# Set-up phase reworked: weight loads split over two DMA queues, scale search and weight splitting reordered, one PSUM bank per cross-partition sum

A Trainium2 kernel in raw Bass, reviewed for correctness before it was run.

## The reference

~~~python
import numpy as np
import jax
import jax.numpy as jnp
def _softmax(x, axis=-1):
    return jax.nn.softmax(x, axis=axis)
def _gelu(x):
    return jax.nn.gelu(x, approximate=True)
def _silu(x):
    return jax.nn.silu(x)
def _sigmoid(x):
    return jax.nn.sigmoid(x)
def _layernorm(x, axis=-1, eps=1e-05):
    m = jnp.mean(x, axis=axis, keepdims=True)
    v = jnp.var(x, axis=axis, keepdims=True)
    return (x - m) / jnp.sqrt(v + eps)
def _scatter_add(tgt, idx, src, axis=0):
    return tgt.at[idx].add(src)
def _segment_sum(src, seg, n):
    return jax.ops.segment_sum(src, seg, n)
kernel_name = 'mk_cond_resid_d1_seqx_r2_bba3f0'
def setup_inputs(seed: int=0):
    np.random.seed(seed)
    _w = jnp.asarray
    def _rec_inputs():
        import jax
        import jax.numpy as jnp
        _rk = jax.random.key(seed)
        x = -0.000125 + 0.9999 * jax.random.normal(jax.random.fold_in(_rk, 1), (16, 512, 512), jnp.float32)
        _lenS = 512 - jax.random.randint(jax.random.fold_in(_rk, 7), (16,), 0, max(1, 512 // 4) + 1, jnp.int32)
        _lenS2 = 512 - jax.random.randint(jax.random.fold_in(_rk, 8), (16,), 0, max(1, 512 // 4) + 1, jnp.int32)
        cond_1024 = -0.00493535 + 1.00056 * jax.random.normal(jax.random.fold_in(_rk, 11), (16, 512), jnp.float32)
        return (x, cond_1024)
    x, cond_1024 = _rec_inputs()
    def _L0_cond_setup():
        import jax, jax.numpy as jnp
        import numpy as np
        import math
        N, T, D, H = (64, 256, 512, 512)
        key = jax.random.key(seed)
        k1, k2, k3, k4 = jax.random.split(key, 4)
        x = jax.random.normal(k1, (N, T, D), dtype=jnp.float32)
        h0 = jax.random.normal(k2, (N, H), dtype=jnp.float32)
        Wx = jax.random.normal(k3, (D, 4 * H), dtype=jnp.float32) / math.sqrt(D)
        Wh = jax.random.normal(k4, (H, 4 * H), dtype=jnp.float32) / math.sqrt(H)
        b = jnp.zeros((4 * H,), dtype=jnp.float32)
        return {'x': x, 'h0': h0, 'Wx': Wx, 'Wh': Wh, 'b': b}
    _L0_cond_all = _L0_cond_setup()
    _L0_cond_in = {k: v for k, v in _L0_cond_all.items() if k in ('Wx', 'Wh', 'b')}
    del _L0_cond_all
    return {'x': x, 'cond_1024': cond_1024, 'L0_cond_Wx': _L0_cond_in['Wx'], 'L0_cond_Wh': _L0_cond_in['Wh'], 'L0_cond_b': _L0_cond_in['b']}
def reference(x, cond_1024, L0_cond_Wx, L0_cond_Wh, L0_cond_b):
    import jax
    import jax.numpy as jnp
    def _L0_cond_ref(x, h0, Wx, Wh, b):
        import jax, jax.numpy as jnp
        import numpy as np
        import math
        N, T, D, H = (64, 256, 512, 512)
        Hdim = h0.shape[1]
        xW = jnp.einsum('ntd,dg->ntg', x, Wx) + b
        def step(carry, xw_t):
            prev_h, prev_c = carry
            a = xw_t + prev_h @ Wh
            i = jax.nn.sigmoid(a[:, :Hdim])
            f = jax.nn.sigmoid(a[:, Hdim:2 * Hdim])
            o = jax.nn.sigmoid(a[:, 2 * Hdim:3 * Hdim])
            g = jnp.tanh(a[:, 3 * Hdim:])
            next_c = f * prev_c + i * g
            next_h = o * jnp.tanh(next_c)
            return ((next_h, next_c), next_h)
        c0 = jnp.zeros_like(h0)
        _, hs = jax.lax.scan(step, (h0, c0), jnp.swapaxes(xW, 0, 1))
        return jnp.swapaxes(hs, 0, 1)
    x = x + _L0_cond_ref(x, cond_1024, L0_cond_Wx, L0_cond_Wh, L0_cond_b)
    return x
_drawn_inputs = setup_inputs
def setup_inputs(seed=0):
    import zlib
    import numpy as np
    out = dict(_drawn_inputs(seed))
    spreads = {'L0_cond_b': (0.0, 0.1)}
    factors = {}
    for name, (base, spread) in spreads.items():
        noise = np.random.default_rng([zlib.crc32(name.encode()), seed]).standard_normal(out[name].shape)
        drawn = base * np.exp(spread * noise) if base else spread * noise
        out[name] = jnp.asarray(drawn.astype(out[name].dtype))
    for name, factor in factors.items():
        out[name] = (out[name] * factor).astype(out[name].dtype)
    return out
~~~

## The kernel before

This version passed the check below.

~~~python
from contextlib import ExitStack
import concourse.bass as bass
from concourse import mybir
ALU = mybir.AluOpType
ACT = mybir.ActivationFunctionType
AX = mybir.AxisListType
F32 = mybir.dt.float32
F16 = mybir.dt.float16
I32 = mybir.dt.int32
TINY = 2.0 ** -60
G, Q, C, B = 4, 4, 4, 16
NG = 2
CHUNK = 16
QUARTER = 4
QUARTERS = CHUNK // QUARTER
GATE_ORDER = (3, 1, 0, 2)
def lstm_kernel(nc, x, h0, wx, wh, bias, out):
    P, T = out.shape[0], out.shape[1]
    F = C * B
    CHUNKS = T // CHUNK
    HALF = CHUNK // 2
    GL = 256
    assert P == 128 and T % CHUNK == 0 and CHUNKS >= 2 and x.shape[1] == T
    with ExitStack() as ctx:
        def sb(name, shape, dt):
            return ctx.enter_context(nc.sbuf_tensor(name, shape, dt))
        def psum(name, shape, dt):
            return ctx.enter_context(nc.psum_tensor(name, shape, dt))
        def sem(name):
            return ctx.enter_context(nc.semaphore(name))
        w32 = {k: sb(f"{k}32", [128, C, NG * Q, GL], F32) for k in ("wx", "wh")}
        w_high = {k: sb(f"{k}_high", [128, C, NG * Q, GL], F16) for k in ("wx", "wh")}
        w_low = {k: sb(f"{k}_low", [128, C, NG * Q, GL], F16) for k in ("wx", "wh")}
        b_rows = sb("b_rows", [128, NG, GL], F32)
        h0_feat = sb("h0_feat", [128, C, B], F32)
        ones = sb("ones", [128, 128], F32)
        w_tops = sb("w_tops", [128, 2, C], F32)
        tops = sb("tops", [128, 3], F32)
        bounds = sb("bounds", [128, 3], F32)
        exponents = sb("exponents", [128, 3], I32)
        scale_bits = sb("scale_bits", [128, 3], I32)
        inverse_bits = sb("inverse_bits", [128, 3], I32)
        wx_scale, wh_scale, h0_scale = (scale_bits[:, n:n + 1].bitcast(F32) for n in range(3))
        wx_inverse, wh_inverse = (inverse_bits[:, n:n + 1].bitcast(F32) for n in range(2))
        half_scale = sb("half_scale", [128, 2], F32)
        top_scale = sb("top_scale", [128, 1], F32)
        h0_cap = sb("h0_cap", [128, 1], F32)
        factors = sb("factors", [128, 4], F32)
        x_tops = sb("x_tops", [128, 4], F32)
        x_top = sb("x_top", [128, 1], F32)
        x_bound = sb("x_bound", [128, 1], F32)
        x_exponent = sb("x_exponent", [128, 1], I32)
        x_scale_bits = sb("x_scale_bits", [128, 1], I32)
        acc_scale = sb("acc_scale", [128, 1], F32)
        scales = [sb(f"scales{i}", [128, 4], F32) for i in range(2)]
        inverses = [sb(f"inverses{i}", [128, 4], I32) for i in range(2)]
        x_ring = [sb(f"x_ring{i}", [128, CHUNK, F], F32) for i in range(2)]
        x_halves = sb("x_halves", [128, CHUNK, C, 2, B], F16)
        out_ring = [sb(f"out_ring{i}", [128, HALF, F], F32) for i in range(2)]
        h_halves = [sb(f"h_halves{i}", [128, C, 3, B], F16) for i in range(2)]
        h_feat = [sb(f"h_feat{i}", [128, C, B], F32) for i in range(2)]
        turned = [sb(f"turned{n}", [128, 8, 2, B], F32) for n in range(NG)]
        preact = [sb(f"preact{n}", [128, 8, B], F32) for n in range(NG)]
        gates = [[sb(f"gates{p}{n}", [128, 5, 2 * B], F32) for n in range(NG)] for p in range(2)]
        products = [sb(f"products{n}", [128, 2, 2 * B], F32) for n in range(NG)]
        o_gate = [sb(f"o_gate{n}", [128, 2 * B], F32) for n in range(NG)]
        cell_tanh = [sb(f"cell_tanh{n}", [128, 2 * B], F32) for n in range(NG)]
        acc = [[psum(f"acc{p}{n}", [128, 512], F32) for n in range(NG)] for p in range(2)]
        sums = psum("sums", [128, 512], F32)
        w_loaded = {k: [sem(f"{k}_loaded{c}") for c in range(C)] for k in ("wx", "wh")}
        b_loaded = sem("b_loaded")
        h0_loaded = sem("h0_loaded")
        x_loaded = [sem(f"x_loaded{i}") for i in range(2)]
        out_free = [sem(f"out_free{i}") for i in range(2)]
        ones_ready = sem("ones_ready")
        zeroed = sem("zeroed")
        dve_setup = sem("dve_setup")
        tops_ready = sem("tops_ready")
        sums_ready = sem("sums_ready")
        wx_scale_ready = sem("wx_scale_ready")
        wh_scale_ready = sem("wh_scale_ready")
        wx_high_done = sem("wx_high_done")
        wh_high_done = sem("wh_high_done")
        wx_low_done = sem("wx_low_done")
        wh_low_done = sem("wh_low_done")
        b_ready = sem("b_ready")
        x_tops_done = sem("x_tops_done")
        x_top_ready = sem("x_top_ready")
        x_sum_ready = sem("x_sum_ready")
        x_scale_ready = sem("x_scale_ready")
        scale_step = sem("scale_step")
        x_high_ready = sem("x_high_ready")
        x_ready = sem("x_ready")
        acc_opened = sem("acc_opened")
        bias_placed = sem("bias_placed")
        acc_ready = sem("acc_ready")
        turned_ready = sem("turned_ready")
        preact_ready = sem("preact_ready")
        gates_ready = sem("gates_ready")
        products_ready = sem("products_ready")
        cell_ready = sem("cell_ready")
        cell_tanh_ready = sem("cell_tanh_ready")
        h_high_ready = sem("h_high_ready")
        h_feat_ready = sem("h_feat_ready")
        h_ready = sem("h_ready")
        out_ready = sem("out_ready")
        block = ctx.enter_context(nc.Block())
        @block.sync
        def _(sp):
            sp.dma_start(x_ring[0][:], x[:, 0:CHUNK, :]).then_inc(x_loaded[0], 16)
            for c in range(C):
                sp.dma_start(w32["wx"][:, c], wx[:, c]).then_inc(w_loaded["wx"][c], 16)
            sp.dma_start(x_ring[1][:], x[:, CHUNK:2 * CHUNK, :]).then_inc(x_loaded[1], 16)
            for chunk in range(CHUNKS):
                for half in range(2):
                    first = chunk * CHUNK + half * HALF
                    sp.wait_ge(out_ready, first + HALF)
                    sp.dma_start(out[:, first:first + HALF, :], out_ring[half][:]).then_inc(out_free[half], 16)
                if chunk + 2 < CHUNKS:
                    first = (chunk + 2) * CHUNK
                    sp.dma_start(x_ring[chunk % 2][:], x[:, first:first + CHUNK, :]).then_inc(x_loaded[chunk % 2], 16)
            for half in range(2):
                sp.wait_ge(out_free[half], 16 * CHUNKS + 1)
        @block.gpsimd
        def _(pool):
            pool.memset(ones[:], 1.0).then_inc(ones_ready, 1)
            for p in range(2):
                pool.memset(h_halves[p][:], 0.0).then_inc(zeroed, 1)
                for n in range(NG):
                    pool.memset(gates[p][n][:], 0.0).then_inc(zeroed, 1)
            for half in range(2):
                pool.memset(out_ring[half][:], 0.0).then_inc(out_free[half], 1)
        @block.scalar
        def _(act):
            act.dma_start(b_rows[:], bias).then_inc(b_loaded, 16)
            act.dma_start(h0_feat[:], h0).then_inc(h0_loaded, 16)
            for c in range(C):
                act.dma_start(w32["wh"][:, c], wh[:, c]).then_inc(w_loaded["wh"][c], 16)
            def high_of_w(k, n, c, done):
                act.activation(w_high[k][:, c, :, 0:64], w32[k][:, c, :, 0:64], ACT.Copy, scale=scale_bits[:, n:n + 1].bitcast(F32))
                act.activation(w_high[k][:, c, :, 64:GL], w32[k][:, c, :, 64:GL], ACT.Copy, scale=half_scale[:, n:n + 1])\
                    .then_inc(done, 1)
            act.wait_ge(wx_scale_ready, 1)
            for c in range(C):
                high_of_w("wx", 0, c, wx_high_done)
            act.wait_ge(wh_scale_ready, 1)
            for c in range(C):
                high_of_w("wh", 1, c, wh_high_done)
            def high_of_x(chunk, q):
                steps = slice(QUARTER * q, QUARTER * q + QUARTER)
                act.activation(x_halves[:, steps, :, 0, :], x_ring[chunk % 2][:, steps, :].rearrange("p t (c b) -> p t c b", b=B),
                               ACT.Copy, scale=scales[chunk % 2][:, 0:1]).then_inc(x_high_ready, 1)
            rescale = [act.alloc_register(f"rescale{p}") for p in range(2)]
            b_scale = [act.alloc_register(f"b_scale{p}") for p in range(2)]
            act.wait_ge(x_loaded[0], 16)
            act.wait_ge(x_scale_ready, 1)
            high_of_x(0, 0)
            high_of_x(0, 1)
            act.reg_load(rescale[0], inverses[0][0:1, 3:4])
            act.reg_load(b_scale[0], scales[0][0:1, 3:4].bitcast(I32))
            def place_bias(t):
                for n in range(NG):
                    act.activation(acc[t % 2][n][:, 0:GL], b_rows[:, n], ACT.Copy, scale=b_scale[t // CHUNK % 2])\
                        .then_inc(bias_placed, 1)
            act.wait_ge(b_ready, 1)
            act.wait_ge(acc_opened, 2 * NG)
            place_bias(0)
            for t in range(T):
                par = t % 2
                chunk, at = divmod(t, CHUNK)
                if t + 1 < T:
                    place_bias(t + 1)
                for n in range(NG):
                    act.wait_ge(preact_ready, NG * t + n + 1)
                    act.activation(gates[par][n][:, 1:5, :], preact[n][:].rearrange("p (g c) b -> p g (c b)", g=G), ACT.Tanh,
                                   scale=rescale[chunk % 2]).then_inc(gates_ready, 1)
                for n in range(NG):
                    act.wait_ge(cell_ready, NG * t + n + 1)
                    act.activation(cell_tanh[n][:], gates[1 - par][n][:, 0, :], ACT.Tanh, scale=0.5)\
                        .then_inc(cell_tanh_ready, 1)
                if at in (0, 1):
                    high_of_x(chunk, at + 2)
                if at in (13, 14) and chunk + 1 < CHUNKS:
                    if at == 13:
                        act.wait_ge(x_loaded[(chunk + 1) % 2], 16 * ((chunk + 1) // 2 + 1))
                        act.wait_ge(x_scale_ready, chunk + 2)
                    high_of_x(chunk + 1, at - 13)
                    if at == 14:
                        act.reg_load(rescale[(chunk + 1) % 2], inverses[(chunk + 1) % 2][0:1, 3:4])
                        act.reg_load(b_scale[(chunk + 1) % 2], scales[(chunk + 1) % 2][0:1, 3:4].bitcast(I32))
        @block.tensor
        def _(pe):
            pe.wait_ge(ones_ready, 1)
            pe.wait_ge(x_top_ready, 1)
            pe.matmul(sums[:, 8:9], ones[:], x_top[:], start=True, stop=True).then_inc(x_sum_ready, 1)
            pe.wait_ge(tops_ready, 1)
            pe.matmul(sums[:, 0:1], ones[:], tops[:, 0:1], start=True, stop=True).then_inc(sums_ready, 1)
            pe.wait_ge(tops_ready, 2)
            pe.matmul(sums[:, 1:3], ones[:], tops[:, 1:3], start=True, stop=True).then_inc(sums_ready, 1)
            def input_part(slot, par, n):
                for c in range(C):
                    for w in (w_high["wx"], w_low["wx"]):
                        for j in range(Q):
                            pe.matmul(acc[par][n][32 * j:32 * j + 32, 0:GL], x_halves[:, slot, c], w[:, c, n * Q + j],
                                      start=False, stop=False, skip_group_check=True)
            def recurrent_low(par, n, of):
                for c in of:
                    for j in range(Q):
                        pe.matmul(acc[par][n][32 * j:32 * j + 32, 0:GL], h_halves[1 - par][:, c, 0:2], w_low["wh"][:, c, n * Q + j],
                                  start=False, stop=False, skip_group_check=True)
            def recurrent_high(par, n, of):
                for c in of:
                    for j in range(Q):
                        last = pe.matmul(acc[par][n][32 * j:32 * j + 32, 0:GL], h_halves[1 - par][:, c, 1:3], w_high["wh"][:, c, n * Q + j],
                                         start=False, stop=c == C - 1, skip_group_check=True)
                return last
            pe.wait_ge(wx_low_done, C)
            pe.wait_ge(zeroed, 6)
            for p in range(2):
                for n in range(NG):
                    for j in range(Q):
                        opened = pe.matmul(acc[p][n][32 * j:32 * j + 32, 0:GL], h_halves[0][:, 0, 0:2], w_high["wx"][:, 0, j],
                                           start=True, stop=False, skip_group_check=True)
                    opened.then_inc(acc_opened, 1)
            pe.wait_ge(x_ready, 1)
            for n in range(NG):
                pe.wait_ge(bias_placed, n + 1)
                input_part(0, 0, n)
            pe.wait_ge(wh_low_done, C)
            for t in range(T):
                par = t % 2
                chunk, at = divmod(t, CHUNK)
                pe.wait_ge(h_high_ready, NG * t + 1)
                recurrent_low(par, 0, (0, 1))
                recurrent_low(par, 1, (0, 1))
                pe.wait_ge(h_ready, NG * t + 1)
                recurrent_high(par, 0, (0, 1))
                pe.wait_ge(h_high_ready, NG * t + 2)
                recurrent_low(par, 0, (2, 3))
                pe.wait_ge(h_ready, NG * t + 2)
                recurrent_high(par, 0, (2, 3)).then_inc(acc_ready, 1)
                recurrent_high(par, 1, (0, 1))
                recurrent_low(par, 1, (2, 3))
                recurrent_high(par, 1, (2, 3)).then_inc(acc_ready, 1)
                if at == 9 and chunk + 1 < CHUNKS:
                    pe.wait_ge(x_top_ready, chunk + 2)
                    pe.matmul(sums[:, 8:9], ones[:], x_top[:], start=True, stop=True).then_inc(x_sum_ready, 1)
                if t + 1 < T:
                    if (t + 1) % QUARTER == 0:
                        pe.wait_ge(x_ready, (t + 1) // QUARTER + 1)
                    for n in range(NG):
                        pe.wait_ge(bias_placed, NG * (t + 1) + n + 1)
                        input_part((t + 1) % CHUNK, 1 - par, n)
        @block.vector
        def _(dve):
            count = [0]
            def then(ins):
                count[0] += 1
                ins.then_inc(dve_setup, 1)
                dve.wait_ge(dve_setup, count[0])
            def search_w(k, n, c):
                dve.wait_ge(w_loaded[k][c], 16)
                dve.tensor_reduce(w_tops[:, n, c:c + 1], w32[k][:, c], AX.XY, ALU.max, apply_absolute_value=True)\
                    .then_inc(dve_setup, 1)
                count[0] += 1
            def scale_of(a, b):
                then(dve.tensor_scalar(bounds[:, a:b], sums[:, a:b], TINY, None, ALU.max))
                then(dve.tensor_scalar(exponents[:, a:b], bounds[:, a:b].bitcast(I32), 0x7F800000, None, ALU.bitwise_and))
                dve.tensor_scalar(scale_bits[:, a:b], exponents[:, a:b], -1.0, float((127 + 14 + 127) << 23), ALU.mult, ALU.add)
                then(dve.tensor_scalar(inverse_bits[:, a:b], exponents[:, a:b], float(-(14 << 23)), None, ALU.add))
            def low_of_w(k, n, c, high_done, done):
                dve.wait_ge(high_done, c + 1)
                dve.scalar_tensor_tensor(w_low[k][:, c, :, 0:64], w32[k][:, c, :, 0:64], scale_bits[:, n:n + 1].bitcast(F32),
                                         w_high[k][:, c, :, 0:64], ALU.mult, ALU.subtract)
                dve.scalar_tensor_tensor(w_low[k][:, c, :, 64:GL], w32[k][:, c, :, 64:GL], half_scale[:, n:n + 1],
                                         w_high[k][:, c, :, 64:GL], ALU.mult, ALU.subtract).then_inc(done, 1)
            dve.wait_ge(x_loaded[0], 16)
            dve.tensor_reduce(x_top[:], x_ring[0][:], AX.XY, ALU.max, apply_absolute_value=True).then_inc(x_top_ready, 1)
            dve.wait_ge(zeroed, 6)
            dve.wait_ge(b_loaded, 16)
            dve.tensor_scalar(b_rows[:, :, 64:GL], b_rows[:, :, 64:GL], 0.5, None, ALU.mult).then_inc(b_ready, 1)
            dve.wait_ge(h0_loaded, 16)
            then(dve.tensor_reduce(tops[:, 2:3], h0_feat[:], AX.XY, ALU.max, apply_absolute_value=True))
            for c in range(C):
                search_w("wx", 0, c)
            dve.wait_ge(dve_setup, count[0])
            dve.tensor_reduce(tops[:, 0:1], w_tops[:, 0], AX.X, ALU.max).then_inc(tops_ready, 1)
            search_w("wh", 1, 0)
            dve.wait_ge(sums_ready, 1)
            scale_of(0, 1)
            dve.tensor_scalar(half_scale[:, 0:1], wx_scale, 0.5, None, ALU.mult).then_inc(wx_scale_ready, 1)
            dve.wait_ge(wx_scale_ready, 1)
            for c in range(1, C):
                search_w("wh", 1, c)
                low_of_w("wx", 0, c - 1, wx_high_done, wx_low_done)
            dve.wait_ge(dve_setup, count[0])
            dve.tensor_reduce(tops[:, 1:2], w_tops[:, 1], AX.X, ALU.max).then_inc(tops_ready, 1)
            low_of_w("wx", 0, C - 1, wx_high_done, wx_low_done)
            dve.wait_ge(sums_ready, 2)
            scale_of(1, 3)
            dve.tensor_scalar(half_scale[:, 1:2], wh_scale, 0.5, None, ALU.mult).then_inc(wh_scale_ready, 1)
            dve.tensor_scalar(top_scale[:], wh_scale, 2.0 ** 13, None, ALU.mult)
            dve.tensor_scalar(h0_cap[:], wh_scale, h0_scale, None, ALU.mult)
            dve.tensor_copy(factors[:, 0:1], wx_inverse)
            dve.tensor_scalar(factors[:, 1:2], wh_inverse, 0.5, None, ALU.mult)
            dve.tensor_copy(factors[:, 2:3], wh_inverse)
            then(dve.memset(factors[:, 3:4], 1.0))
            def x_bound_of():
                dve.tensor_scalar(x_bound[:], sums[:, 8:9], TINY, None, ALU.max).then_inc(scale_step, 1)
            def x_exponent_of():
                dve.tensor_scalar(x_exponent[:], x_bound[:].bitcast(I32), 0x7F800000, None, ALU.bitwise_and).then_inc(scale_step, 1)
            def x_scale_of():
                dve.tensor_scalar(x_scale_bits[:], x_exponent[:], -1.0, float((127 + 14 + 127) << 23), ALU.mult, ALU.add)\
                    .then_inc(scale_step, 1)
            def acc_scale_of():
                dve.tensor_scalar(acc_scale[:], x_scale_bits[:].bitcast(F32), wx_scale, top_scale[:], ALU.mult, ALU.min)\
                    .then_inc(scale_step, 1)
            def scales_of(par):
                dve.tensor_scalar(scales[par][:], factors[:], acc_scale[:], None, ALU.mult).then_inc(scale_step, 1)
            def inverses_of(par):
                dve.tensor_scalar(inverses[par][:], scales[par][:].bitcast(I32), -1.0, float(254 << 23), ALU.mult, ALU.add)\
                    .then_inc(x_scale_ready, 1)
            dve.wait_ge(x_sum_ready, 1)
            x_bound_of()
            dve.wait_ge(scale_step, 1)
            x_exponent_of()
            dve.wait_ge(scale_step, 2)
            x_scale_of()
            dve.wait_ge(scale_step, 3)
            acc_scale_of()
            dve.wait_ge(scale_step, 4)
            then(dve.tensor_scalar(acc_scale[:], acc_scale[:], h0_cap[:], None, ALU.min))
            scales_of(0)
            dve.wait_ge(scale_step, 5)
            inverses_of(0)
            dve.wait_ge(x_scale_ready, 1)
            dve.tensor_scalar(h_halves[1][:, :, 1, :], h0_feat[:], scales[0][:, 2:3], None, ALU.mult).then_inc(h_high_ready, NG)
            dve.wait_ge(h_high_ready, NG)
            dve.scalar_tensor_tensor(h_halves[1][:, :, 2, :], h0_feat[:], scales[0][:, 2:3], h_halves[1][:, :, 1, :],
                                     ALU.mult, ALU.subtract).then_inc(h_ready, NG)
            def low_of_x(chunk, q):
                steps = slice(QUARTER * q, QUARTER * q + QUARTER)
                halves = x_halves[:, steps].rearrange("p t c s b -> p (t c) s b")
                dve.wait_ge(x_high_ready, QUARTERS * chunk + q + 1)
                dve.scalar_tensor_tensor(halves[:, :, 1, :], x_ring[chunk % 2][:, steps, :].rearrange("p t (c b) -> p (t c) b", b=B),
                                         scales[chunk % 2][:, 0:1], halves[:, :, 0, :], ALU.mult, ALU.subtract).then_inc(x_ready, 1)
            low_of_x(0, 0)
            low_of_x(0, 1)
            for c in range(C):
                low_of_w("wh", 1, c, wh_high_done, wh_low_done)
            for t in range(T):
                par = t % 2
                chunk, at = divmod(t, CHUNK)
                later = (chunk + 1) % 2
                following = (t + 1) // CHUNK % 2
                nth = [NG * t + n + 1 for n in range(NG)]
                def turn(n):
                    dve.wait_ge(acc_ready, nth[n])
                    dve.transpose(turned[n][:].rearrange("p g s b -> p (g s b)"), acc[par][n][:, 0:GL]).then_inc(turned_ready, 1)
                def add_halves(n):
                    dve.wait_ge(turned_ready, nth[n])
                    dve.tensor_tensor(preact[n][:], turned[n][:, :, 0, :], turned[n][:, :, 1, :], ALU.add).then_inc(preact_ready, 1)
                def gate_products(n):
                    dve.wait_ge(gates_ready, nth[n])
                    dve.scalar_tensor_tensor(products[n][:], gates[par][n][:, 2:4, :], 1.0, gates[par][n][:, 0:2, :],
                                             ALU.add, ALU.mult).then_inc(products_ready, 1)
                def output_gate(n):
                    dve.tensor_scalar(o_gate[n][:], gates[par][n][:, 4, :], 1.0, scales[following][:, 1:2], ALU.add, ALU.mult)
                def new_cell(n):
                    dve.wait_ge(products_ready, nth[n])
                    dve.scalar_tensor_tensor(gates[1 - par][n][:, 0, :], products[n][:, 0, :], 0.5, products[n][:, 1, :],
                                             ALU.mult, ALU.add).then_inc(cell_ready, 1)
                def high_of_h(n):
                    og, ct = (k[n][:].rearrange("p (c b) -> p c b", b=B) for k in (o_gate, cell_tanh))
                    dve.wait_ge(cell_tanh_ready, nth[n])
                    dve.tensor_tensor(h_halves[par][:, 2 * n:2 * n + 2, 1, :], og, ct, ALU.mult).then_inc(h_high_ready, 1)
                def full_h(n):
                    og, ct = (k[n][:].rearrange("p (c b) -> p c b", b=B) for k in (o_gate, cell_tanh))
                    dve.tensor_tensor(h_feat[par][:, 2 * n:2 * n + 2, :], og, ct, ALU.mult).then_inc(h_feat_ready, 1)
                def low_of_h(n):
                    cs = slice(2 * n, 2 * n + 2)
                    dve.wait_ge(h_feat_ready, nth[n])
                    dve.tensor_tensor(h_halves[par][:, cs, 2, :], h_feat[par][:, cs, :], h_halves[par][:, cs, 1, :], ALU.subtract)\
                        .then_inc(h_ready, 1)
                turn(0)
                add_halves(0)
                turn(1)
                add_halves(1)
                gate_products(0)
                output_gate(0)
                new_cell(0)
                gate_products(1)
                output_gate(1)
                high_of_h(0)
                new_cell(1)
                full_h(0)
                low_of_h(0)
                high_of_h(1)
                full_h(1)
                low_of_h(1)
                half, slot = divmod(at, HALF)
                if slot == 0:
                    dve.wait_ge(out_free[half], 16 * chunk + 1)
                dve.scalar_tensor_tensor(out_ring[half][:, slot, :], h_feat[par][:].rearrange("p c b -> p (c b)"),
                                         inverses[following][:, 2:3].bitcast(F32), x_ring[chunk % 2][:, at, :],
                                         ALU.mult, ALU.add).then_inc(out_ready, 1)
                if at in (1, 2):
                    low_of_x(chunk, at + 1)
                if chunk + 1 == CHUNKS:
                    continue
                if at in (3, 4, 5, 6):
                    if at == 3:
                        dve.wait_ge(x_loaded[later], 16 * ((chunk + 1) // 2 + 1))
                    q = at - 3
                    dve.tensor_reduce(x_tops[:, q:q + 1], x_ring[later][:, QUARTER * q:QUARTER * q + QUARTER, :], AX.XY, ALU.max,
                                      apply_absolute_value=True).then_inc(x_tops_done, 1)
                elif at == 8:
                    dve.wait_ge(x_tops_done, QUARTERS * (chunk + 1))
                    dve.tensor_reduce(x_top[:], x_tops[:], AX.X, ALU.max).then_inc(x_top_ready, 1)
                elif at == 10:
                    dve.wait_ge(x_sum_ready, chunk + 2)
                    x_bound_of()
                elif at == 11:
                    dve.wait_ge(scale_step, 5 * chunk + 6)
                    x_exponent_of()
                    dve.wait_ge(scale_step, 5 * chunk + 7)
                    x_scale_of()
                elif at == 12:
                    dve.wait_ge(scale_step, 5 * chunk + 8)
                    acc_scale_of()
                    dve.wait_ge(scale_step, 5 * chunk + 9)
                    scales_of(later)
                elif at == 13:
                    dve.wait_ge(scale_step, 5 * chunk + 10)
                    inverses_of(later)
                elif at in (14, 15):
                    low_of_x(chunk + 1, at - 14)
def kernel(**inputs):
    import numpy as np
    from concourse import bacc
    from concourse.bass_utils import run_bass_kernel_spmd
    nc = bacc.Bacc("TRN2", target_bir_lowering=False, num_devices=1)
    x = np.asarray(inputs["x"])
    T = x.shape[1]
    def features_first(a):
        return a.reshape(B, -1, Q, C, 32).transpose(2, 4, 1, 3, 0).reshape(128, -1, C * B)
    def weight_tiles(w):
        w = w.reshape(Q, C, 32, G, Q, NG, 2, 32)[:, :, :, GATE_ORDER]
        return w.transpose(0, 2, 1, 5, 4, 3, 6, 7).reshape(128, C, NG * Q, 256)
    def bias_rows(b):
        rows = np.zeros((Q, 2, B, NG, 256), b.dtype)
        rows[:, 0] = b.reshape(G, Q, NG, 2, 32)[list(GATE_ORDER)].transpose(1, 2, 0, 3, 4).reshape(Q, 1, NG, 256)
        return rows.reshape(128, NG, 256)
    laid = {
        "x": features_first(x),
        "h0": features_first(np.asarray(inputs["cond_1024"])[:, None]).reshape(128, C, B),
        "wx": weight_tiles(np.asarray(inputs["L0_cond_Wx"])),
        "wh": weight_tiles(np.asarray(inputs["L0_cond_Wh"])),
        "b": bias_rows(np.asarray(inputs["L0_cond_b"])),
    }
    arrays, args = {}, []
    for name, a in laid.items():
        a = np.ascontiguousarray(a)
        arrays[f"in_{name}"] = a
        args.append(nc.dram_tensor(f"in_{name}", a.shape, mybir.dt.from_np(a.dtype), kind="ExternalInput").ap())
    args.append(nc.dram_tensor("out_0", (128, T, C * B), F32, kind="ExternalOutput").ap())
    lstm_kernel(nc, *args)
    r = run_bass_kernel_spmd(nc, [arrays], core_ids=[0])
    y = np.asarray(r.results[0]["out_0"])
    return np.ascontiguousarray(y.reshape(Q, 32, T, C, B).transpose(4, 2, 0, 3, 1).reshape(B, T, Q * C * 32))
~~~

## The change

The change shortens the time before the first LSTM step. Each weight slab is loaded in two halves, one issued from the sync queue and one from the scalar queue, with the weights ahead of the bias. The scale searches, the high and low weight splits and the first input quarters are interleaved so that VectorE and ScalarE wait less on each other. The three cross-partition sums each get their own PSUM bank, so one can be read while another is written; the arithmetic and the step loop are meant to stay the same.

~~~diff
--- before.py
+++ after.py
@@ -65,9 +65,11 @@
         products = [sb(f"products{n}", [128, 2, 2 * B], F32) for n in range(NG)]
         o_gate = [sb(f"o_gate{n}", [128, 2 * B], F32) for n in range(NG)]
         cell_tanh = [sb(f"cell_tanh{n}", [128, 2 * B], F32) for n in range(NG)]
         acc = [[psum(f"acc{p}{n}", [128, 512], F32) for n in range(NG)] for p in range(2)]
-        sums = psum("sums", [128, 512], F32)
+        wx_sums = psum("wx_sums", [128, 512], F32)
+        wh_sums = psum("wh_sums", [128, 512], F32)
+        x_sums = psum("x_sums", [128, 512], F32)
         w_loaded = {k: [sem(f"{k}_loaded{c}") for c in range(C)] for k in ("wx", "wh")}
         b_loaded = sem("b_loaded")
         h0_loaded = sem("h0_loaded")
         x_loaded = [sem(f"x_loaded{i}") for i in range(2)]
@@ -106,11 +108,13 @@
         out_ready = sem("out_ready")
         block = ctx.enter_context(nc.Block())
         @block.sync
         def _(sp):
+            for c in range(C):
+                sp.dma_start(w32["wx"][:, c, 0:Q], wx[:, c, 0:Q]).then_inc(w_loaded["wx"][c], 16)
             sp.dma_start(x_ring[0][:], x[:, 0:CHUNK, :]).then_inc(x_loaded[0], 16)
             for c in range(C):
-                sp.dma_start(w32["wx"][:, c], wx[:, c]).then_inc(w_loaded["wx"][c], 16)
+                sp.dma_start(w32["wh"][:, c, 0:Q], wh[:, c, 0:Q]).then_inc(w_loaded["wh"][c], 16)
             sp.dma_start(x_ring[1][:], x[:, CHUNK:2 * CHUNK, :]).then_inc(x_loaded[1], 16)
             for chunk in range(CHUNKS):
                 for half in range(2):
                     first = chunk * CHUNK + half * HALF
@@ -131,32 +135,36 @@
             for half in range(2):
                 pool.memset(out_ring[half][:], 0.0).then_inc(out_free[half], 1)
         @block.scalar
         def _(act):
+            for c in range(C):
+                act.dma_start(w32["wx"][:, c, Q:], wx[:, c, Q:]).then_inc(w_loaded["wx"][c], 16)
+            act.dma_start(h0_feat[:], h0).then_inc(h0_loaded, 16)
+            for c in range(C):
+                act.dma_start(w32["wh"][:, c, Q:], wh[:, c, Q:]).then_inc(w_loaded["wh"][c], 16)
             act.dma_start(b_rows[:], bias).then_inc(b_loaded, 16)
-            act.dma_start(h0_feat[:], h0).then_inc(h0_loaded, 16)
-            for c in range(C):
-                act.dma_start(w32["wh"][:, c], wh[:, c]).then_inc(w_loaded["wh"][c], 16)
             def high_of_w(k, n, c, done):
                 act.activation(w_high[k][:, c, :, 0:64], w32[k][:, c, :, 0:64], ACT.Copy, scale=scale_bits[:, n:n + 1].bitcast(F32))
                 act.activation(w_high[k][:, c, :, 64:GL], w32[k][:, c, :, 64:GL], ACT.Copy, scale=half_scale[:, n:n + 1])\
                     .then_inc(done, 1)
             act.wait_ge(wx_scale_ready, 1)
             for c in range(C):
                 high_of_w("wx", 0, c, wx_high_done)
-            act.wait_ge(wh_scale_ready, 1)
-            for c in range(C):
-                high_of_w("wh", 1, c, wh_high_done)
             def high_of_x(chunk, q):
                 steps = slice(QUARTER * q, QUARTER * q + QUARTER)
                 act.activation(x_halves[:, steps, :, 0, :], x_ring[chunk % 2][:, steps, :].rearrange("p t (c b) -> p t c b", b=B),
                                ACT.Copy, scale=scales[chunk % 2][:, 0:1]).then_inc(x_high_ready, 1)
             rescale = [act.alloc_register(f"rescale{p}") for p in range(2)]
             b_scale = [act.alloc_register(f"b_scale{p}") for p in range(2)]
+            act.wait_ge(wh_scale_ready, 1)
+            high_of_w("wh", 1, 0, wh_high_done)
             act.wait_ge(x_loaded[0], 16)
             act.wait_ge(x_scale_ready, 1)
             high_of_x(0, 0)
+            high_of_w("wh", 1, 1, wh_high_done)
             high_of_x(0, 1)
+            high_of_w("wh", 1, 2, wh_high_done)
+            high_of_w("wh", 1, 3, wh_high_done)
             act.reg_load(rescale[0], inverses[0][0:1, 3:4])
             act.reg_load(b_scale[0], scales[0][0:1, 3:4].bitcast(I32))
             def place_bias(t):
                 for n in range(NG):
@@ -191,13 +199,13 @@
         @block.tensor
         def _(pe):
             pe.wait_ge(ones_ready, 1)
             pe.wait_ge(x_top_ready, 1)
-            pe.matmul(sums[:, 8:9], ones[:], x_top[:], start=True, stop=True).then_inc(x_sum_ready, 1)
+            pe.matmul(x_sums[:, 0:1], ones[:], x_top[:], start=True, stop=True).then_inc(x_sum_ready, 1)
             pe.wait_ge(tops_ready, 1)
-            pe.matmul(sums[:, 0:1], ones[:], tops[:, 0:1], start=True, stop=True).then_inc(sums_ready, 1)
+            pe.matmul(wx_sums[:, 0:1], ones[:], tops[:, 0:1], start=True, stop=True).then_inc(sums_ready, 1)
             pe.wait_ge(tops_ready, 2)
-            pe.matmul(sums[:, 1:3], ones[:], tops[:, 1:3], start=True, stop=True).then_inc(sums_ready, 1)
+            pe.matmul(wh_sums[:, 1:3], ones[:], tops[:, 1:3], start=True, stop=True).then_inc(sums_ready, 1)
             def input_part(slot, par, n):
                 for c in range(C):
                     for w in (w_high["wx"], w_low["wx"]):
                         for j in range(Q):
@@ -243,9 +251,9 @@
                 recurrent_low(par, 1, (2, 3))
                 recurrent_high(par, 1, (2, 3)).then_inc(acc_ready, 1)
                 if at == 9 and chunk + 1 < CHUNKS:
                     pe.wait_ge(x_top_ready, chunk + 2)
-                    pe.matmul(sums[:, 8:9], ones[:], x_top[:], start=True, stop=True).then_inc(x_sum_ready, 1)
+                    pe.matmul(x_sums[:, 0:1], ones[:], x_top[:], start=True, stop=True).then_inc(x_sum_ready, 1)
                 if t + 1 < T:
                     if (t + 1) % QUARTER == 0:
                         pe.wait_ge(x_ready, (t + 1) // QUARTER + 1)
                     for n in range(NG):
@@ -258,13 +266,13 @@
                 count[0] += 1
                 ins.then_inc(dve_setup, 1)
                 dve.wait_ge(dve_setup, count[0])
             def search_w(k, n, c):
-                dve.wait_ge(w_loaded[k][c], 16)
+                dve.wait_ge(w_loaded[k][c], 32)
                 dve.tensor_reduce(w_tops[:, n, c:c + 1], w32[k][:, c], AX.XY, ALU.max, apply_absolute_value=True)\
                     .then_inc(dve_setup, 1)
                 count[0] += 1
-            def scale_of(a, b):
+            def scale_of(sums, a, b):
                 then(dve.tensor_scalar(bounds[:, a:b], sums[:, a:b], TINY, None, ALU.max))
                 then(dve.tensor_scalar(exponents[:, a:b], bounds[:, a:b].bitcast(I32), 0x7F800000, None, ALU.bitwise_and))
                 dve.tensor_scalar(scale_bits[:, a:b], exponents[:, a:b], -1.0, float((127 + 14 + 127) << 23), ALU.mult, ALU.add)
                 then(dve.tensor_scalar(inverse_bits[:, a:b], exponents[:, a:b], float(-(14 << 23)), None, ALU.add))
@@ -273,41 +281,26 @@
                 dve.scalar_tensor_tensor(w_low[k][:, c, :, 0:64], w32[k][:, c, :, 0:64], scale_bits[:, n:n + 1].bitcast(F32),
                                          w_high[k][:, c, :, 0:64], ALU.mult, ALU.subtract)
                 dve.scalar_tensor_tensor(w_low[k][:, c, :, 64:GL], w32[k][:, c, :, 64:GL], half_scale[:, n:n + 1],
                                          w_high[k][:, c, :, 64:GL], ALU.mult, ALU.subtract).then_inc(done, 1)
-            dve.wait_ge(x_loaded[0], 16)
-            dve.tensor_reduce(x_top[:], x_ring[0][:], AX.XY, ALU.max, apply_absolute_value=True).then_inc(x_top_ready, 1)
-            dve.wait_ge(zeroed, 6)
-            dve.wait_ge(b_loaded, 16)
-            dve.tensor_scalar(b_rows[:, :, 64:GL], b_rows[:, :, 64:GL], 0.5, None, ALU.mult).then_inc(b_ready, 1)
-            dve.wait_ge(h0_loaded, 16)
-            then(dve.tensor_reduce(tops[:, 2:3], h0_feat[:], AX.XY, ALU.max, apply_absolute_value=True))
             for c in range(C):
                 search_w("wx", 0, c)
             dve.wait_ge(dve_setup, count[0])
             dve.tensor_reduce(tops[:, 0:1], w_tops[:, 0], AX.X, ALU.max).then_inc(tops_ready, 1)
-            search_w("wh", 1, 0)
+            dve.wait_ge(x_loaded[0], 16)
+            dve.tensor_reduce(x_top[:], x_ring[0][:], AX.XY, ALU.max, apply_absolute_value=True).then_inc(x_top_ready, 1)
             dve.wait_ge(sums_ready, 1)
-            scale_of(0, 1)
+            scale_of(wx_sums, 0, 1)
             dve.tensor_scalar(half_scale[:, 0:1], wx_scale, 0.5, None, ALU.mult).then_inc(wx_scale_ready, 1)
+            dve.wait_ge(h0_loaded, 16)
+            then(dve.tensor_reduce(tops[:, 2:3], h0_feat[:], AX.XY, ALU.max, apply_absolute_value=True))
             dve.wait_ge(wx_scale_ready, 1)
-            for c in range(1, C):
+            for c in range(C):
                 search_w("wh", 1, c)
-                low_of_w("wx", 0, c - 1, wx_high_done, wx_low_done)
             dve.wait_ge(dve_setup, count[0])
             dve.tensor_reduce(tops[:, 1:2], w_tops[:, 1], AX.X, ALU.max).then_inc(tops_ready, 1)
-            low_of_w("wx", 0, C - 1, wx_high_done, wx_low_done)
-            dve.wait_ge(sums_ready, 2)
-            scale_of(1, 3)
-            dve.tensor_scalar(half_scale[:, 1:2], wh_scale, 0.5, None, ALU.mult).then_inc(wh_scale_ready, 1)
-            dve.tensor_scalar(top_scale[:], wh_scale, 2.0 ** 13, None, ALU.mult)
-            dve.tensor_scalar(h0_cap[:], wh_scale, h0_scale, None, ALU.mult)
-            dve.tensor_copy(factors[:, 0:1], wx_inverse)
-            dve.tensor_scalar(factors[:, 1:2], wh_inverse, 0.5, None, ALU.mult)
-            dve.tensor_copy(factors[:, 2:3], wh_inverse)
-            then(dve.memset(factors[:, 3:4], 1.0))
             def x_bound_of():
-                dve.tensor_scalar(x_bound[:], sums[:, 8:9], TINY, None, ALU.max).then_inc(scale_step, 1)
+                dve.tensor_scalar(x_bound[:], x_sums[:, 0:1], TINY, None, ALU.max).then_inc(scale_step, 1)
             def x_exponent_of():
                 dve.tensor_scalar(x_exponent[:], x_bound[:].bitcast(I32), 0x7F800000, None, ALU.bitwise_and).then_inc(scale_step, 1)
             def x_scale_of():
                 dve.tensor_scalar(x_scale_bits[:], x_exponent[:], -1.0, float((127 + 14 + 127) << 23), ALU.mult, ALU.add)\
@@ -325,30 +318,46 @@
             dve.wait_ge(scale_step, 1)
             x_exponent_of()
             dve.wait_ge(scale_step, 2)
             x_scale_of()
+            low_of_w("wx", 0, 0, wx_high_done, wx_low_done)
+            dve.wait_ge(sums_ready, 2)
+            scale_of(wh_sums, 1, 3)
+            dve.tensor_scalar(half_scale[:, 1:2], wh_scale, 0.5, None, ALU.mult).then_inc(wh_scale_ready, 1)
+            low_of_w("wx", 0, 1, wx_high_done, wx_low_done)
+            dve.tensor_scalar(top_scale[:], wh_scale, 2.0 ** 13, None, ALU.mult)
+            dve.tensor_scalar(h0_cap[:], wh_scale, h0_scale, None, ALU.mult)
+            dve.tensor_copy(factors[:, 0:1], wx_inverse)
+            dve.tensor_scalar(factors[:, 1:2], wh_inverse, 0.5, None, ALU.mult)
+            dve.tensor_copy(factors[:, 2:3], wh_inverse)
+            then(dve.memset(factors[:, 3:4], 1.0))
             dve.wait_ge(scale_step, 3)
             acc_scale_of()
             dve.wait_ge(scale_step, 4)
             then(dve.tensor_scalar(acc_scale[:], acc_scale[:], h0_cap[:], None, ALU.min))
             scales_of(0)
             dve.wait_ge(scale_step, 5)
             inverses_of(0)
+            low_of_w("wx", 0, 2, wx_high_done, wx_low_done)
+            low_of_w("wx", 0, 3, wx_high_done, wx_low_done)
+            dve.wait_ge(zeroed, 6)
             dve.wait_ge(x_scale_ready, 1)
             dve.tensor_scalar(h_halves[1][:, :, 1, :], h0_feat[:], scales[0][:, 2:3], None, ALU.mult).then_inc(h_high_ready, NG)
             dve.wait_ge(h_high_ready, NG)
             dve.scalar_tensor_tensor(h_halves[1][:, :, 2, :], h0_feat[:], scales[0][:, 2:3], h_halves[1][:, :, 1, :],
                                      ALU.mult, ALU.subtract).then_inc(h_ready, NG)
+            dve.wait_ge(b_loaded, 16)
+            dve.tensor_scalar(b_rows[:, :, 64:GL], b_rows[:, :, 64:GL], 0.5, None, ALU.mult).then_inc(b_ready, 1)
             def low_of_x(chunk, q):
                 steps = slice(QUARTER * q, QUARTER * q + QUARTER)
                 halves = x_halves[:, steps].rearrange("p t c s b -> p (t c) s b")
                 dve.wait_ge(x_high_ready, QUARTERS * chunk + q + 1)
                 dve.scalar_tensor_tensor(halves[:, :, 1, :], x_ring[chunk % 2][:, steps, :].rearrange("p t (c b) -> p (t c) b", b=B),
                                          scales[chunk % 2][:, 0:1], halves[:, :, 0, :], ALU.mult, ALU.subtract).then_inc(x_ready, 1)
-            low_of_x(0, 0)
-            low_of_x(0, 1)
             for c in range(C):
                 low_of_w("wh", 1, c, wh_high_done, wh_low_done)
+                if c < 2:
+                    low_of_x(0, c)
             for t in range(T):
                 par = t % 2
                 chunk, at = divmod(t, CHUNK)
                 later = (chunk + 1) % 2
~~~

## The check

The check is the build for the chip, then a run in the instruction-level simulator with its race detector on. The run must end, and the outputs must be finite and agree with the reference within bounds. The ways it can end:

A. it passes
B. a data race: two accesses to the same memory (SBUF, PSUM or DRAM) that nothing orders, a PSUM bank conflict among them
C. a semaphore race: a wait that different increments can meet, or an increment or clear that is not ordered with a wait and can change what the wait sees
D. deadlock or hang: instructions wait on each other for ever, whether the build finds the cycle, the simulator stops, or the run times out
E. NaN or inf turns up in an output or on the way
F. wrong values: finite, but they differ from the reference by more than the check allows
G. a read of memory that was never written or still holds another tile's data, or an access out of bounds
H. the build refuses the kernel: no space, an operand or instruction that the hardware rules do not allow, or a check of the builder such as low-precision accumulation
I. the chip stops the program with an error

## The review, before the run

**Weight loads, the largest change.** Each `w_loaded[k][c]` now receives 16 from an SP DMA of `[:, c, 0:Q]` and 16 from an ACT DMA of `[:, c, Q:]`. The two destinations are disjoint and together cover all eight blocks. The only wait is `dve.wait_ge(w_loaded[k][c], 32)`, the full total, so neither DMA can meet it alone, nor can a mix of partial increments. ACT reads `w32` only after `wx_scale_ready` or `wh_scale_ready`. DVE raises those after searching all four slabs, so ACT is ordered behind both DMAs.

**PSUM.** Four `acc` banks plus `wx_sums`, `wh_sums` and `x_sums` make seven of eight.
- The new overlap is `x_bound_of` reading `x_sums` while PE may be writing `wh_sums`. These are different banks.
- `wx_sums` is read after `sums_ready` 1, and `wh_sums[:, 1:3]` after `sums_ready` 2. Each column read is a column written.
- The rewrite of `x_sums` at `at == 9` waits for `x_top_ready`, which DVE raises long after its previous read.

**PE start-up order.** PE waits `x_top_ready` 1, then `tops_ready` 1, then `tops_ready` 2. DVE raises `tops_ready` 1, then `x_top_ready` 1, and only then waits `sums_ready` 1. No cycle arises. `tops[:, 2:3]` is now written after `sums_ready` 1, so not during PE's read of `tops[:, 0:1]`, and it is complete through `then` before `tops_ready` 2.

**Counts.** `dve_setup` runs 1–4 (wx search), 5–7 (wx scale), 8 (h0), 9–12 (wh search), 13–15 (wh scale), 16 (`memset` of `factors`) and 17 (minimum with `h0_cap`). Every wait uses the running count. `scale_step` still reaches 5 in set-up, so `5 * chunk + 6` in the loop holds.

**ACT against DVE.**
- ACT runs wx 0–3, wh 0, x 0, wh 1, x 1, wh 2, wh 3.
- DVE consumes wx 0, raises `wh_scale_ready`, consumes wx 1, raises `x_scale_ready`, then wx 2 and wx 3. It goes on with wh 0, x 0, wh 1, x 1, wh 2, wh 3.
- ACT's wait on `wh_scale_ready` needs only wx 0 done; its wait on `x_scale_ready` needs wx 0 and 1 done and wh scaled. All of these come earlier in ACT's program.
- The bias scaling raises `b_ready` before DVE's first wait on a wh half, and PE opens the accumulators after `wx_low_done` 4. `place_bias(0)` therefore cannot block.

**Same-engine hazards.** `half_scale[:, 1:2]`, `top_scale`, `h0_cap` and all `factors` columns precede `then(dve.memset(factors[:, 3:4], 1.0))`, whose wait covers them before `acc_scale_of`. `half_scale[:, 0:1]` is covered by `dve.wait_ge(wx_scale_ready, 1)`. `scales[0]` is covered by `scale_step` 5.

**New concurrency on small tensors, the place of least trust.** DVE now writes `scale_bits[:, 1:3]` and `half_scale[:, 1:2]` while ACT may still be reading column 0 of each for wx 1–3. The old code waited for all four wx highs first. The bytes are disjoint in every partition, so this is safe if the detector compares exact footprints. The passing version already depends on that: PE reads `h_halves[1 - par][:, c, 0:2]` while DVE writes the interleaved index 2.

**Moved waits.** `zeroed` 6 still precedes DVE's first write to `h_halves[1]` and every gate write. PE has its own wait on `zeroed`. `b_loaded` precedes the in-place halving of `b_rows`. `h0_loaded` precedes every use of `h0_feat`.

**Build and numerics.** No reference to the old `sums` tensor remains; `scale_of` takes it as a parameter. SBUF use and the semaphore count are unchanged. `reg_load` still follows `x_scale_ready`. Every formula is the same and the step loop changes only its sum bank, so values should match the passing version.

Chances: A 91%, B 3%, C 2%, D 1%, E 0.5%, F 1%, G 0.5%, H 0.5%, I 0.5%.

Forecast: A.

## The result

The version passed the check.

## An earlier try

An earlier version of this change failed with a data race:

~~~text
PsumBankConflict: PSUM bank conflict (core 0): PE WRITE(sums) and the earlier DVE READ(sums) both use PSUM bank 4, partitions 0-31, and nothing orders them: the earlier instruction is DVE instruction #18 and engine PE is only synchronized with DVE instructions through #17. Two engines may not access one 2048-byte PSUM bank within the same 32-partition quadrant at the same time, reads included and whether or not their bytes overlap (here partitions 0-127 on DVE and 0-127 on PE): the bank is one single-ported RAM per partition and the hardware does not arbitrate. On trn2 the NEFF runs to completion and NRT reports TRAINIUM_NC_ERROR_TYPE_PSUM_COLLISION (NRT_EXEC_COMPLETED_WITH_ERR, code 1004), a colliding read can return corrupted data and a colliding Activation or DVE write is mostly dropped; measured for every pairing of a PE write, an Activation read or write and a DVE read or write in one block, clean across quadrants and across banks. Order the two with a semaphore wait, or put them on different banks. (neuron-cc's scheduler fences such pairs, in a pass concourse does not run; Tile serializes the accesses to each PSUM bank.)
[cut]
~~~

From that version to this one:

~~~diff
--- before.py
+++ after.py
@@ -66,7 +66,9 @@
         o_gate = [sb(f"o_gate{n}", [128, 2 * B], F32) for n in range(NG)]
         cell_tanh = [sb(f"cell_tanh{n}", [128, 2 * B], F32) for n in range(NG)]
         acc = [[psum(f"acc{p}{n}", [128, 512], F32) for n in range(NG)] for p in range(2)]
-        sums = psum("sums", [128, 512], F32)
+        wx_sums = psum("wx_sums", [128, 512], F32)
+        wh_sums = psum("wh_sums", [128, 512], F32)
+        x_sums = psum("x_sums", [128, 512], F32)
         w_loaded = {k: [sem(f"{k}_loaded{c}") for c in range(C)] for k in ("wx", "wh")}
         b_loaded = sem("b_loaded")
         h0_loaded = sem("h0_loaded")
@@ -198,11 +200,11 @@
         def _(pe):
             pe.wait_ge(ones_ready, 1)
             pe.wait_ge(x_top_ready, 1)
-            pe.matmul(sums[:, 8:9], ones[:], x_top[:], start=True, stop=True).then_inc(x_sum_ready, 1)
+            pe.matmul(x_sums[:, 0:1], ones[:], x_top[:], start=True, stop=True).then_inc(x_sum_ready, 1)
             pe.wait_ge(tops_ready, 1)
-            pe.matmul(sums[:, 0:1], ones[:], tops[:, 0:1], start=True, stop=True).then_inc(sums_ready, 1)
+            pe.matmul(wx_sums[:, 0:1], ones[:], tops[:, 0:1], start=True, stop=True).then_inc(sums_ready, 1)
             pe.wait_ge(tops_ready, 2)
-            pe.matmul(sums[:, 1:3], ones[:], tops[:, 1:3], start=True, stop=True).then_inc(sums_ready, 1)
+            pe.matmul(wh_sums[:, 1:3], ones[:], tops[:, 1:3], start=True, stop=True).then_inc(sums_ready, 1)
             def input_part(slot, par, n):
                 for c in range(C):
                     for w in (w_high["wx"], w_low["wx"]):
@@ -250,7 +252,7 @@
                 recurrent_high(par, 1, (2, 3)).then_inc(acc_ready, 1)
                 if at == 9 and chunk + 1 < CHUNKS:
                     pe.wait_ge(x_top_ready, chunk + 2)
-                    pe.matmul(sums[:, 8:9], ones[:], x_top[:], start=True, stop=True).then_inc(x_sum_ready, 1)
+                    pe.matmul(x_sums[:, 0:1], ones[:], x_top[:], start=True, stop=True).then_inc(x_sum_ready, 1)
                 if t + 1 < T:
                     if (t + 1) % QUARTER == 0:
                         pe.wait_ge(x_ready, (t + 1) // QUARTER + 1)
@@ -269,7 +271,7 @@
                 dve.tensor_reduce(w_tops[:, n, c:c + 1], w32[k][:, c], AX.XY, ALU.max, apply_absolute_value=True)\
                     .then_inc(dve_setup, 1)
                 count[0] += 1
-            def scale_of(a, b):
+            def scale_of(sums, a, b):
                 then(dve.tensor_scalar(bounds[:, a:b], sums[:, a:b], TINY, None, ALU.max))
                 then(dve.tensor_scalar(exponents[:, a:b], bounds[:, a:b].bitcast(I32), 0x7F800000, None, ALU.bitwise_and))
                 dve.tensor_scalar(scale_bits[:, a:b], exponents[:, a:b], -1.0, float((127 + 14 + 127) << 23), ALU.mult, ALU.add)
@@ -287,7 +289,7 @@
             dve.wait_ge(x_loaded[0], 16)
             dve.tensor_reduce(x_top[:], x_ring[0][:], AX.XY, ALU.max, apply_absolute_value=True).then_inc(x_top_ready, 1)
             dve.wait_ge(sums_ready, 1)
-            scale_of(0, 1)
+            scale_of(wx_sums, 0, 1)
             dve.tensor_scalar(half_scale[:, 0:1], wx_scale, 0.5, None, ALU.mult).then_inc(wx_scale_ready, 1)
             dve.wait_ge(h0_loaded, 16)
             then(dve.tensor_reduce(tops[:, 2:3], h0_feat[:], AX.XY, ALU.max, apply_absolute_value=True))
@@ -297,7 +299,7 @@
             dve.wait_ge(dve_setup, count[0])
             dve.tensor_reduce(tops[:, 1:2], w_tops[:, 1], AX.X, ALU.max).then_inc(tops_ready, 1)
             def x_bound_of():
-                dve.tensor_scalar(x_bound[:], sums[:, 8:9], TINY, None, ALU.max).then_inc(scale_step, 1)
+                dve.tensor_scalar(x_bound[:], x_sums[:, 0:1], TINY, None, ALU.max).then_inc(scale_step, 1)
             def x_exponent_of():
                 dve.tensor_scalar(x_exponent[:], x_bound[:].bitcast(I32), 0x7F800000, None, ALU.bitwise_and).then_inc(scale_step, 1)
             def x_scale_of():
@@ -319,7 +321,7 @@
             x_scale_of()
             low_of_w("wx", 0, 0, wx_high_done, wx_low_done)
             dve.wait_ge(sums_ready, 2)
-            scale_of(1, 3)
+            scale_of(wh_sums, 1, 3)
             dve.tensor_scalar(half_scale[:, 1:2], wh_scale, 0.5, None, ALU.mult).then_inc(wh_scale_ready, 1)
             low_of_w("wx", 0, 1, wx_high_done, wx_low_done)
             dve.tensor_scalar(top_scale[:], wh_scale, 2.0 ** 13, None, ALU.mult)
~~~

## Which parts matter

Each of these was run through the same check:

- the change without its part at lines 135 to 155 (from `act.dma_start(b_rows[:], bias).then_inc(b_loaded, 16)`) of the kernel before: failed with a data race ("RaceCondition: Single-core race (core 0) / WRITE(wh32) without proper synchronization with prior op WRITE(wh32) that updates wh_loaded0 to 16, but this WRITE only waited on wh_loaded0 >= 0. Both are SDMA packets (numbered per (queue, engine) ring, over the whole run, in the order their producers registered them): prior is packets on HWDGE queue of Activation (qActDynamicHW) engines 0,1,2,3,4,5,6,7,8,9,10,11,12,13,14,15 (#2 on engine 0); current is packets on HWDGE queue of SP (qSPDynamicHW) engines 0,1,2,3,4,5,6,7,8,9,10,11,12,13,14,15 (#5 on engine 0): ")

## Why

**One bank per sum.** The earlier try had the same set-up order but one tensor `sums`, and failed with a PSUM bank conflict between a PE write and DVE instruction #18. Counting DVE's instructions from one, without waits:
- 1–4: the wx searches.
- 5: the reduction into `tops[:, 0:1]`.
- 6: `x_top`.
- 7–10: `scale_of`.
- 11: `half_scale`.
- 12: `tops[:, 2:3]`.
- 13–16: the wh searches.
- 17: the reduction into `tops[:, 1:2]`, which raises `tops_ready` to 2.
- 18: `x_bound_of`.

PE's matmul into `sums[:, 1:3]` has `pe.wait_ge(tops_ready, 2)` as its latest wait on DVE, so it is ordered behind 17 and not behind 18. This matches the message's "only synchronized with DVE instructions through #17".

The columns were disjoint, 8 against 1:3, and that did not help. The kernel before escaped because DVE waited for `sums_ready` 2 before `x_bound_of`, so the matmul had finished. The new order moves the read ahead of that wait.

Separate `x_sums` and `wh_sums` remove the shared bank. The Trainium skill's page "PSUM — Partial Sum Buffer" gives the same rule: accesses collide by bank and 32-partition quadrant, and different banks run clean. With four `acc` banks, seven of eight are used.

**Split weight loads.** SP writes `w32[k][:, c, 0:Q]` and ACT writes `w32[k][:, c, Q:]`, so nothing needs to order the two DMAs.

The run without the rewritten scalar-queue part failed on this. ACT again loaded all of `wh[:, c]` while SP loaded its first half, and the detector reported two unordered writes to `wh32`. By reading, that version would also leave `w_loaded["wx"]` at 16 under a wait for 32; the report does not reach that point.

The reader waits for the whole total, `dve.wait_ge(w_loaded[k][c], 32)`. Leaving 16 there could release the search before both halves had landed (not run). The skill's page "DMA: Bandwidth & Descriptors" says that only a DMA's full count of 16 means its data has landed, and that when two DMAs in flight share a semaphore the increments of one can meet a wait meant for the other.

**Start-up waits.** PE's wait for `x_top_ready` stands before the matmul that raises `sums_ready` to 1. DVE computes `x_top` just before `dve.wait_ge(sums_ready, 1)`. With that reduction placed after the wait, DVE would wait for PE's matmul and PE for DVE's reduction, for ever (not run).

**Interleaved splits.** ACT issues the four wx highs before `act.wait_ge(wh_scale_ready, 1)`. DVE needs `wx_high_done` 1 in `low_of_w("wx", 0, 0, ...)` before it raises `wh_scale_ready`. Hoisting ACT's wait above its wx loop would therefore deadlock: ACT would stand before its first wx high, DVE before its wh scale, each waiting for the other (not run).

**Neighbouring columns.** DVE writes `scale_bits[:, 1:3]` and `half_scale[:, 1:2]` while ACT may still read column 0 for wx 1–3, and no semaphore orders these. The bytes are disjoint, and the run passed with the detector on. A write to column 0 there would be a race (not run).

**Not settled.** No run shows whether three banks were needed. By reading, `x_sums` apart from `wh_sums` removes the reported conflict, and `wx_sums` is read before `tops_ready` reaches 2. No run shows whether the set-up became faster.

## On a chip

No run on a chip is shown, so the time saved and the numerical agreement on silicon stay open. For the bank separation, the skill's PSUM page reports that accesses to different banks ran clean on trn2. For ACT reading one column of `scale_bits` while DVE writes the next, only the disjoint bytes in the code and the simulator pass speak; nothing shown measures it.

## The review in hindsight

The forecast of A was right. The step that decided it was "The new overlap is `x_bound_of` reading `x_sums` while PE may be writing `wh_sums`. These are different banks." That is the very pair on which the earlier try failed while the bank was shared. The code shows the overlap: `x_bound_of` now comes before `dve.wait_ge(sums_ready, 2)`, and the latest DVE increment that PE's matmul waits for is `tops_ready` 2.

The second decisive step was the load check, that the two destinations are "disjoint and together cover all eight blocks" and that the wait is for the full 32. The run without the scalar-queue part broke exactly that disjointness.

The place of least trust, neighbouring columns of `scale_bits` and `half_scale`, was closed by a precedent in the passing kernel. PE reads `h_halves[1 - par][:, c, 0:2]` while DVE writes index 2. That was a sound way to judge whether the detector compares exact footprints. No real flaw shows.

## What to carry to other kernels

When set-up work is reordered, list for each PSUM bank every read and write that now falls between two waits, and compare by bank and quadrant: disjoint columns did not save the earlier try. A wait moved past a read may have been the only order between that read and another engine's write. When a load is split over two queues, check that every issuing engine's destinations are disjoint and cover the tensor, and that each reader waits for the sum of all increments or is ordered behind an engine that did.
